# A change to a kernel

A Trainium2 kernel in raw Bass. Each change is traced through the code before it is run; then its result is given, and at the end why.

## The inputs

From the reference program:

~~~python
kernel_name = 'mk_gnn_ffn_d2_gnn_r8_2f459b'
~~~

The reference program's inputs, by name, type and shape:

~~~text
x: float32 [6250, 256]
src: int32 [200000]
dst: int32 [200000]
L0_gnn_W: float32 [256, 256]
L0_gnn_attn_l: float32 [4, 64]
L0_gnn_attn_r: float32 [4, 64]
L0_gnn_bias: float32 [256]
L0_ffn_gate_w: float32 [256, 8]
L0_ffn_gate_b: float32 [8]
L0_ffn_w1: float32 [8, 256, 1024]
L0_ffn_b1: float32 [8, 1024]
L0_ffn_w2: float32 [8, 1024, 256]
L0_ffn_b2: float32 [8, 256]
L1_gnn_W0: float32 [256, 256]
L1_gnn_b0: float32 [256]
L1_gnn_g0: float32 [256]
L1_gnn_bt0: float32 [256]
L1_gnn_W1: float32 [256, 256]
L1_gnn_b1: float32 [256]
L1_gnn_g1: float32 [256]
L1_gnn_bt1: float32 [256]
L1_ffn_Wr: float32 [256, 8]
L1_ffn_br: float32 [8]
L1_ffn_ln_g: float32 [8, 256]
L1_ffn_ln_b: float32 [8, 256]
L1_ffn_W1: float32 [8, 256, 1024]
L1_ffn_b1: float32 [8, 1024]
L1_ffn_W2: float32 [8, 1024, 256]
L1_ffn_b2: float32 [8, 256]
~~~

## The kernel

This version passes the check below. Parts that the changes do not touch are left out, as marked.

~~~python
import math
from contextlib import ExitStack
import numpy as np
import concourse.bass as bass
from concourse import mybir
F32 = mybir.dt.float32
I32 = mybir.dt.int32
BF16 = mybir.dt.bfloat16
F16 = mybir.dt.float16
F32R = mybir.dt.float32r
ALU = mybir.AluOpType
ACT = mybir.ActivationFunctionType
AX_X = mybir.AxisListType.X
RMAX = bass.bass_isa.ReduceOp.max
P = 128
D = 256
# ... lines 17 to 20 left out
TB = 7
# ... lines 22 to 27 left out
EB = 256
NB = math.ceil(E / EB)
NBP = NB + 2
UN = 16
GS = 8
RB = 4
# ... lines 34 to 41 left out
assert UN % GS == 0 and GS % RB == 0 and UN % (2 * NS) == 0
PCH = math.ceil(PAIRS / P)
PCOL = PCH * P
AW = 264
GW = D + HEADS
# ... lines 47 to 87 left out
assert NVB * VB == NBP * EB and NVB <= P
assert KEYS <= 512 and BP % OR == 0 and UW >= PG and UNITS % UR == 0
assert NG * TB == NT
CT = 7
NC = NT // CT
CW = CT * P
assert NC * CT == NT and NC % 2 == 1
def wait(eng, sem, value):
    if isinstance(value, int) and value <= 0:
        return
    eng.wait_ge(sem, value)
# ... lines 99 to 104 left out
        self.eng, self.sem, self.n = eng, sem, 0
# ... lines 106 to 109 left out
def build(nc, x, src, dst, g0_w, g0_al, g0_ar, g0_bias, f0_gw, f0_gb, f0_w1, f0_b1, f0_w2, f0_b2,
# ... lines 111 to 114 left out
    src_cols = nc.dram_tensor("src_cols", [P, PCOL * 2], I32).ap()
    dst_cols = nc.dram_tensor("dst_cols", [P, PCOL * 2], F32).ap()
    near_rows = nc.dram_tensor("near_rows", [PAIRS * EB], F16).ap()
    table0 = nc.dram_tensor("table0", [NT * P, AW], F32).ap()
    counts = nc.dram_tensor("counts", [VT * P, AT], F16).ap()
# ... lines 120 to 125 left out
    with ExitStack() as ctx:
# ... lines 127 to 130 left out
        def sem(name):
            taken.append(nc.alloc_semaphore(name=name))
            return taken[-1]
        def reuse_semaphores():
            nc.clear_and_free_semaphores(taken)
            taken.clear()
# ... lines 137 to 148 left out
        acc = acc_flat.rearrange("p (t d) -> p t d", t=NT)
        acc_x = room(AW)
        src_sb = room(PCOL * 2).bitcast(I32)
        dst_sb = room(PCOL * 2)
        onehot = room(GS * EB).rearrange("p (u j n) -> p u j n", u=GS, j=2)
        got = room(GS * 2 * AW).rearrange("p (u j n) -> p u j n", u=GS, j=2)
        msg = room(RB * 2 * AW).rearrange("p (u j n) -> p u j n", u=RB, j=2)
# ... lines 156 to 172 left out
        assert send_at + 2 * 2 * TB * RW <= ARENA
        zeros_at = (NT + 1) * AW + 4 * PCOL + GS * EB + 2 * GS * AW + 2 * RB * AW + P
        parts = nc.alloc_sbuf_tensor_at("parts", [P, NT * 2 * D], F32R, offset=arena_at).ap()
        ring_at = NT * 2 * D
        a_ring = arena[:, ring_at:ring_at + AT // 2].bitcast(F16).rearrange("p (c n) -> p c n", c=NC)
# ... lines 178 to 185 left out
        iota_n = sb("iota_n", [P, P])
        rings = sb("rings", [P, TB * (D + AW)])
        y_ring = rings[:, 0:TB * D].rearrange("p (t d) -> p t d", t=TB)
        yt_ring = sb("yt_ring", [P, 3, D])
        stage_flat = rings[:, TB * D:]
        stage = stage_flat.rearrange("p (t d) -> p t d", t=TB)
        onehot_t = stage_flat[:, 0:TR * P].bitcast(BF16).rearrange("p (u e) -> p u e", u=TR)
        near_bc = dst_sb[:, 0:NS * EB].bitcast(F16).rearrange("p (s u e) -> p s u e", s=NS, u=2)
        hmid = rings[:, 0:2 * FF].rearrange("p (s c n) -> p s c n", s=2, c=FC)
        x_in = rings[:, 2 * FF:2 * FF + 2 * RW].rearrange("p (s d) -> p s d", s=2)
        y_at = 2 * FF + 2 * RW
        y_out = rings[:, y_at:y_at + 2 * D].rearrange("p (s d) -> p s d", s=2)
        y_near = rings[:, y_at + 2 * D:y_at + 3 * D]
        y_mask = rings[:, y_at + 3 * D:y_at + 4 * D].bitcast(I32)
        y_zero = rings[:, y_at + 4 * D:y_at + 4 * D + 1]
        ticket = rings[:, y_at + 4 * D + 1:y_at + 4 * D + 5].rearrange("p (s n) -> p s n", s=2)
        spare = rings[:, y_at + 4 * D + 5:y_at + 4 * D + 6]
        assert y_at + 4 * D + 6 <= TB * (D + AW)
# ... lines 204 to 209 left out
        assert used[0] <= wgcn_at
        a_wide = sb("a_wide", [P, 2 * CW], F32R)
        centre, total, squares = (rings[:, n * D:(n + 1) * D] for n in range(3))
        own_row = rings[:, 3 * D:5 * D].rearrange("p (u d) -> p u d", u=2)
        square = rings[:, 5 * D:7 * D].rearrange("p (u d) -> p u d", u=2)
# ... lines 215 to 228 left out
        idx_ring = sb("idx_ring", [P, 2 * GS], I32)
# ... lines 230 to 239 left out
        def pair_of(i, u):
            return UN // 2 * i + u // 2 + HALF * (u % 2)
# ... lines 242 to 246 left out
        with nc.Block() as block:
            @block.gpsimd
            def _(pool):
# ... lines 250 to 258 left out
                link(pool.iota(iota_n[:, :], pattern=[[1, P]], base=0, channel_multiplier=0,
# ... lines 260 to 294 left out
        def count_plan():
# ... lines 296 to 299 left out
            block16 = tmp(AT).bitcast(F16).rearrange("p (u a n) -> p u a n", u=2, a=NT)
            lanes16 = tmp(P * LB // 2).bitcast(F16).rearrange("p (n u) -> p n u", u=LB)
            bcols16 = tmp(BCOL // 2).bitcast(F16)
            both = tmp(VT * P // 2)
            kcols16 = both[:, 0:BCOL // 2].bitcast(F16)
# ... lines 305 to 314 left out
            assert at[0] <= NT * AW
            at[0] = (NT + 1) * AW + 4 * PCOL
            onehot_at = at[0]
            onehot16 = onehot.rearrange("p u j n -> p (u j n)").bitcast(BF16).rearrange(
                "p (u j n w) -> p u j n w", u=GS, j=2, w=2)
            tmp(GS * EB + GS * 2 * AW)
            msg_at = at[0]
            oh_b = onehot.rearrange("p u j n -> p (u j n)")[:, 0:OR * P // 2].bitcast(BF16).rearrange(
# ... lines 323 to 332 left out
            assert 2 * BCOL <= AT
# ... lines 334 to 336 left out
            assert max(at[0], gat_at) <= er_at
            ptab = arena[0:1, ARENA - BP:].bitcast(I32)
            assert ARENA - BP >= lists_end
            piota, bad = rings[:, 0:BCOL], rings[:, 0:BCOL]
            blank = rings[:, BCOL:BCOL + KEYS // 2].bitcast(BF16)
            keys16 = rings[:, BCOL + KEYS // 2:BCOL + KEYS // 2 + KB * KEYS // 2].bitcast(F16).rearrange(
                "p (n u) -> p n u", u=KB)
            assert BCOL + (KB + 1) * KEYS // 2 <= TB * (D + AW)
# ... lines 345 to 352 left out
            assert ROWS[-1][2] > 0 and 512 * len(ROWS) >= BCOL
# ... lines 354 to 357 left out
            def count_dve(dve):
# ... lines 359 to 367 left out
                    link(dve.tensor_tensor(later[0:NVB, :, :],
                                           iota_n[0:NVB, :].unsqueeze(1).broadcast_to([NVB, VT, P]),
                                           th_t[0:NVB, :].unsqueeze(2).broadcast_to([NVB, VT, P]), ALU.is_ge))
# ... lines 371 to 403 left out
                    link(dve.tensor_copy(lanes16, iota_n[:, :].unsqueeze(2).broadcast_to([P, P, LB])))
# ... lines 405 to 425 left out
                    pe.wait_ge(v_, mark["last"])
                    for h in range(4):
                        last = pe.matmul(psum[h][:, 0:Q], ones[0:1, :], last_f[:, h * Q:(h + 1) * Q],
                                         start=True, stop=True)
                    last.then_inc(pe_, 1)
                    pe.wait_ge(v_, mark["later"])
                    for t in range(VT):
                        last = pe.matmul(psum[4][:, t:t + 1], later[0:NVB, t, :], ones16[0:NVB, :],
                                         start=True, stop=True)
                    last.then_inc(pe_, 1)
                    pe.wait_ge(v_, mark["ind"])
                    def counted(g):
                        return (ones16 if g else first16)[0:height(g), :]
                    for k in range(BK):
                        for g in range(WG):
                            last = pe.matmul(psum[5][:, k:k + 1], ind[0:height(g), g, k * P:(k + 1) * P], counted(g),
                                             start=(g == 0), stop=(g == WG - 1))
                    last.then_inc(pe_, 1)
                    pe.wait_ge(v_, mark["real"])
                    for b, n, w in ROWS:
                        for g in range(WG):
                            pe.matmul(psum[b][0:1, 0:w], counted(g), ind[0:height(g), g, 512 * n:512 * n + w],
                                      start=(g == 0), stop=(g == WG - 1))
                    for g in range(WG):
                        last = pe.matmul(psum[4 if g < 4 else 7][0:1, (g % 4) * P:(g % 4 + 1) * P], pstart[:, g:g + 1],
                                         ident[:, :], start=True, stop=True)
                    last.then_inc(pe_, 1)
            def count_rows(pool):
                    link = Chain(pool, c_)
                    def count(out, pattern, step):
                        link(pool.iota(out, pattern=pattern, base=0, channel_multiplier=step,
                                       allow_small_or_imprecise_dtypes=True))
                    count(crow, [[1, NVB], [0, VB // CH]], 0)
                    count(pnum, [[0, 1]], 1)
                    count(vlow, [[P, VT]], 0)
                    count(wnum, [[P, WG]], 1)
                    count(wlow, [[WIN * P, WG]], WIN)
                    count(pcol, [[P, BK]], 1)
                    count(piota, [[1, BCOL]], 0)
                    count(kiota, [[1, KEYS]], 0)
            def fetch_pairs(pool):
                    for k in range(BK):
                        for a, table in ((src_i, src_pad), (dst_i, dst_pad)):
                            pool.indirect_dma_start(out=by_pair(a)[:, k, :], out_offset=None,
                                                    in_=table.rearrange("(b e) -> b e", e=CH),
                                                    in_offset=bass.IndirectOffsetOnAxis(ap=cidx[:, k:k + 1], axis=0)
                                                    ).then_inc(g_, 16)
                    pool.wait_ge(g_, 32 * BK)
            def attend():
# ... lines 475 to 482 stand in the diff
                s_ld = {u: sem(f"{tag}_ld{u}") for u in KEPT}
                s_keep = [sem(f"{tag}_keep{r}") for r in range(GS)]
# ... lines 485 to 493 stand in the diff
                mark_at = [(4 + u % 2) * 512 + 511 for u in range(UN)]
                banks_w = [psum[u % 2][:, 0:2 * HEADS].rearrange("p (j h) -> p j h", j=2) for u in range(UN)]
                assert mw < 512
                def cook_dve(dve):
                    link = Chain(dve, v_)
                    link(dve.tensor_copy(rel, dst_i))
                    link(dve.tensor_tensor(by_pair(rel), by_pair(rel),
                                           lowcol.unsqueeze(2).broadcast_to([P, BK, CH]), ALU.subtract))
                    link(dve.tensor_scalar(bf_i, src_i, P - 1, None, ALU.bitwise_and))
                    link(dve.tensor_copy(bf, bf_i))
                    link(dve.tensor_scalar(src_i, src_i, ~127, None, ALU.bitwise_and))
                    link(dve.tensor_copy(srcf, src_i))
                    link(dve.scalar_tensor_tensor(out=srcf, in0=srcf, scalar=WIN / P, in1=rel,
                                                  op0=ALU.mult, op1=ALU.add))
                    link(dve.tensor_scalar(bad, rel, float(WIN), None, ALU.is_ge))
                    link(dve.scalar_tensor_tensor(out=bad, in0=rel, scalar=0.0, in1=bad, op0=ALU.is_lt, op1=ALU.add))
                    link(dve.scalar_tensor_tensor(out=srcf, in0=bad, scalar=8192.0, in1=srcf,
                                                  op0=ALU.mult, op1=ALU.add))
                    mark["pairs"] = link.n
                    link(dve.memset(blank, 0.0))
                    link(dve.tensor_copy(keys16, kiota.unsqueeze(2).broadcast_to([P, KEYS, KB])))
                    mark["cooked"] = link.n
                    dve.tensor_scalar(near16, dst_sb, 16384.0, None, ALU.min).then_inc(s_near, 1)
                    for n in range(2 * BK):
                        k, a = n // 2, n % 2
                        dve.wait_ge(pe_, 1 + n)
                        dve.tensor_scalar((kcols16, bcols16)[a][:, k * P:(k + 1) * P], psum[n % 8][:, 0:P], 16384.0, None,
                                          ALU.min).then_inc(t_, 1)
                def cook_pe(pe):
                    pe.wait_ge(v_, mark["pairs"])
                    for n in range(2 * BK):
                        k, a = n // 2, n % 2
                        if n >= 8:
                            pe.wait_ge(t_, n - 7)
                        pe.transpose(psum[n % 8][:, 0:P], by_pair((srcf, bf)[a])[:, k, :],
                                     ident[:, :]).then_inc(pe_, 1)
                hot, done, copied, zeroed = (sem("fill_" + n) for n in ("hot", "done", "copied", "zeroed"))
                clear = sem("clear")
                stored = [sem(f"fill_stored{u}") for u in range(2)]
                by_bank = psum_all[:, :].rearrange("p (b n) -> p b n", b=8)
                def unit(u):
                    r = u % UR
                    return by_bank[:, UW * r:UW * (r + 1), 0:KEYS]
                def load_many(eng, table, lo, n, low, high, why=None):
                    return nc.values_load_multi_w_load_instructions(
                        table[0:1, lo:lo + n], engines=(eng,), min_val=low, max_val=high,
                        skip_runtime_bounds_check_because=why)[1]
                def fill_dve(dve):
                        dve.wait_ge(t_, 2 * BK)
                        for p in range(BP):
                            if p % LB == 0:
                                if p >= OR:
                                    dve.wait_ge(done, (p - OR + LB) // PG)
                                dve.tensor_tensor(oh_b[:, p // LB % (OR // LB), :, :], lanes16,
                                                  bcols16[:, p:p + LB].unsqueeze(1).broadcast_to([P, P, LB]), ALU.is_equal)
                            if p % KB == 0:
                                last = dve.tensor_tensor(oh_k[:, p // KB % (OR // KB), :, :], keys16,
                                                         kcols16[:, p:p + KB].unsqueeze(1).broadcast_to([P, KEYS, KB]),
# ... lines 552 to 556 left out
                        dve.memset(arena[:, AT:(NT + 1) * AW], 0.0).then_inc(clear, 1)
# ... lines 558 to 578 left out
                def fill_act(act):
# ... lines 580 to 584 left out
                        for u in range(UR):
                            act.wait_ge(t_, 2 * BK)
                            act.copy(unit(u), blank.unsqueeze(1).broadcast_to([P, UW, KEYS])).then_inc(zeroed, 1)
                        for u in range(UNITS):
# ... lines 589 to 594 left out
                            act.copy(block16[:, t % 2, :, j * UW * WIN:(j + 1) * UW * WIN].rearrange(
                                         "p a (b v) -> p b a v", b=UW),
                                     unit(u).rearrange("p b (a v) -> p b a v", v=WIN)).then_inc(copied, 1)
                            if u + UR < UNITS:
                                act.wait_ge(copied, u + 1)
                                act.copy(unit(u), blank.unsqueeze(1).broadcast_to([P, UW, KEYS])).then_inc(zeroed, 1)
# ... lines 601 to 605 left out
                        act.copy(acc_flat[:, 0:AT], blank[:, 0:1].broadcast_to([P, AT])).then_inc(clear, 1)
                def final(i):
                    return isinstance(i, int) and i == STEPS - 1
# ... lines 609 to 616 left out
                        skip_runtime_bounds_check_because="four tile numbers, each a count of at most NT, in six bits each")[1]
                    return lambda u: eng.snap((words[u // 4] // (1 << (6 * (u % 4)))) % 64)
                def fetch(pool, r, pair, landed):
                        for j in range(2):
                            pool.indirect_dma_start(out=got[:, r, j, :], out_offset=None, in_=table0,
                                                    in_offset=bass.IndirectOffsetOnAxis(
                                                        ap=src_sb[:, 2 * pair + j:2 * pair + j + 1], axis=0)
                                                    ).then_inc(landed, 16)
                def fetch_edges(pool):
                        for n in range(NKEPT):
                            turn, r = divmod(n, GS)
                            i, k = divmod(n, len(KEPT))
                            wait(pool, s_st[r], 16 * turn)
                            fetch(pool, r, pair_of(i, KEPT[k]), s_keep[r])
                        for i in range(STEPS):
                            for u in LIVE:
                                if i == 0 and u < GS:
                                    pool.wait_ge(s_st[u], 16 * stores[u])
                                else:
                                    pool.wait_ge(s_m, UN * i + u - GS + 1)
                                fetch(pool, u % GS, pair_of(i, u), s_g[u])
                def keep_sp(sp):
                        for n in range(NKEPT):
                            turn, r = divmod(n, GS)
                            sp.wait_ge(s_keep[r], 32 * (turn + 1))
                            sp.dma_start(edge_rows[n * EB:(n + 1) * EB, :].rearrange("(j p) d -> p j d", p=P),
                                         got[:, r, :, :]).then_inc(s_st[r], 16)
                        for r in range(GS):
                            sp.wait_ge(s_st[r], 16 * stores[r])
                def walk_sp(sp):
                        def load(i, u):
                            wait(sp, s_m, UN * i + u - GS + 1)
                            row = (len(KEPT) * i + KEPT.index(u)) * EB
                            sp.dma_start(got[:, u % GS, :, :], edge_rows[bass.ds(row, EB), :].rearrange(
                                "(j p) d -> p j d", p=P)).then_inc(s_ld[u], 16)
                        def load_row(i, v):
                            wait(sp, s_t, UN * i + 2 * (v - NS) + 2)
                            at_ = (UN // 2 * i + v) * 2 * EB
                            sp.dma_start(near_bc[:, v % NS, :, :].rearrange("p u e -> p (u e)"),
                                         near_rows[bass.ds(at_, 2 * EB)].partition_broadcast(P)).then_inc(s_row[v % NS], 16)
                        sp.wait_ge(s_near, 1)
                        for v in range(2):
                            load_row(0, v)
                        def body(i):
                            for u in range(UN):
                                if u % 2 == 0 and (u + 4 < UN or not final(i)):
                                    v = u // 2 + 2
                                    load_row(i + v // (UN // 2), v % (UN // 2))
                                if u in KEPT:
# ... lines 666 to 676 stand in the diff
                            act.wait_ge(s_z, n + 1)
                            act.activation(z, z, ACT.Relu, scale=-1.0).then_inc(s_low, 1)
                            act.wait_ge(s_low, n + 1)
                            wait(act, s_m, n - 1)
                            act.activation(banks_w[u], z, ACT.Exp, scale=-1.0).then_inc(s_w, 1)
                            wait(act, s_a, n - RB + 1)
                            act.activation(msg[:, u % RB, :, D:GW], z, ACT.Exp, scale=-1.0).then_inc(s_den, 1)
                        def collect(i, u, t):
                            n = UN * i + u
# ... lines 686 to 693 stand in the diff
                        def body(i):
                            tile = tiles_of(act, i * (UN // 4), UN // 4, mybir.EngineType.Activation, tpack_acc)
# ... lines 696 to 710 stand in the diff
                            dve.wait_ge(s_row[v % NS], 16 * (UN // 2 // NS * i + v // NS + 1))
                            wait(dve, s_b, UN * i + u - TR + 1)
                            dve.tensor_scalar(onehot_t[:, u % TR, :], near_bc[:, v % NS, u % 2, :], number[:, 0:1], None,
                                              ALU.is_equal).then_inc(s_t, 1)
                        def score_sum(i, u):
                            zsum = zt[:, u % RB, :, :]
                            dve.wait_ge(s_b, UN * i + u + 1)
                            wait(dve, s_den, UN * i + u - RB + 1)
                            dve.tensor_reduce(zsum, banks_e[u].rearrange("p j k h -> p j h k"), AX_X,
                                              ALU.add).then_inc(s_c, 1)
                        def score_left(i, u):
                            zsum = zt[:, u % RB, :, :]
                            dve.wait_ge(s_c, 2 * (UN * i + u) + 1)
                            if u in KEPT:
                                dve.wait_ge(s_ld[u], 16 * (i + 1))
                            else:
                                dve.wait_ge(s_g[u], 32 * (i + 1))
                            dve.tensor_tensor(zsum, zsum, got[:, u % GS, :, D:AW], ALU.add).then_inc(s_c, 1)
                        def score_max(i, u):
                            dve.wait_ge(s_c, 2 * (UN * i + u) + 2)
                            dve.tensor_tensor(zt[:, u % RB, :, 0:4], zt[:, u % RB, :, 0:4], zt[:, u % RB, :, 4:8],
                                              ALU.max).then_inc(s_z, 1)
                        def messages(i, u):
                            dve.wait_ge(s_w, UN * i + u + 1)
                            wait(dve, s_a, UN * i + u - RB + 1)
                            dve.tensor_tensor(
                                msg[:, u % RB, :, 0:D].rearrange("p j (h d) -> p j h d", h=HEADS),
                                got[:, u % GS, :, 0:D].rearrange("p j (h d) -> p j h d", h=HEADS),
# ... lines 739 to 745 stand in the diff
                            if u < RB + 1:
                                make_onehot(0, u)
                        for u in range(3):
                            score_sum(0, u)
                            score_left(0, u)
                            score_max(0, u)
                        messages(0, 0)
                        def body(i):
                            for u in range(UN):
                                ahead = (u + 3 < UN or not final(i)) and (i + (u + 3) // UN, (u + 3) % UN)
                                if ahead:
                                    score_sum(*ahead)
                                if u + 1 < UN or not final(i):
                                    messages(i + (u + 1) // UN, (u + 1) % UN)
                                if ahead:
                                    score_left(*ahead)
                                if u + RB + 1 < UN or not final(i):
                                    make_onehot(i + (u + RB + 1) // UN, (u + RB + 1) % UN)
                                if ahead:
                                    score_max(*ahead)
                                if u + TR - 2 < UN or not final(i):
                                    make_turned(i + (u + TR - 2) // UN, (u + TR - 2) % UN)
                        steps(dve, body)
                        dve.wait_ge(s_acc, PAIRS)
                        shared = dve.value_load(tpack[0:1, PAIRS // 4 - 1:PAIRS // 4], min_val=0, max_val=(1 << 24) - 1)
                        cell = arena[:, bass.ds(dve.snap((shared // (1 << 12)) % 64) * AW, mw)]
                        dve.tensor_tensor(cell, cell, acc_x[:, 0:mw], ALU.add)
                def walk_pe(pe):
                        def spread(i, u, t):
                            pe.wait_ge(s_t, UN * i + u + 1)
                            wait(pe, s_z, UN * i + u - 1)
                            for j in range(2):
                                last = pe.matmul(banks_e[u][:, j, :, :].rearrange("p k h -> p (k h)"),
                                                 onehot_t[:, u % TR, j * P:(j + 1) * P],
                                                 arena16[:, bass.ds(t * 24 + parts_at, 24)], start=True, stop=True)
                            last.then_inc(s_b, 1)
                        def add_up(i, u, other):
# ... lines 783 to 789 stand in the diff
                            for j in range(2):
                                last = pe.matmul(banks_a[u][:, 0:mw], onehot[:, u % GS, j, :], msg[:, u % RB, j, 0:mw],
                                                 start=False, stop=False, skip_group_check=True)
                            last.then_inc(s_a, 1)
                        pe.wait_ge(copied, UNITS)
                        pe.wait_ge(s_one, 1)
                        early = pe.value_load(tpack[0:1, 0:1], min_val=0, max_val=(1 << 24) - 1)
                        for u in range(4):
                            spread(0, u, pe.snap((early // (1 << (6 * u))) % 64))
                        def body(i):
                            some = UN // 4 - (1 if final(i) else 0)
                            tile = tiles_of(pe, i * (UN // 4) + 1, some, mybir.EngineType.PE, tpack)
                            flags = pe.value_load(fresh[0:1, bass.ds(i, 1)], min_val=0, max_val=(1 << UN) - 1)
                            for u in range(UN):
                                add_up(i, u, pe.snap((flags // (1 << u)) % 2))
                                if u + 4 < UN or not final(i):
                                    spread(i + (u + 4) // UN, (u + 4) % UN, tile(u))
                        steps(pe, body)
                with nc.Block() as block:
                    @block.vector
                    def _(dve):
                        cook_dve(dve)
                        fill_dve(dve)
                        walk_dve(dve)
                    @block.gpsimd
                    def _(pool):
                        fetch_edges(pool)
                    @block.sync
                    def _(sp):
                        keep_sp(sp)
                        walk_sp(sp)
                    @block.tensor
                    def _(pe):
                        cook_pe(pe)
                        fill_pe(pe)
                        walk_pe(pe)
                    @block.scalar
                    def _(act):
                        fill_act(act)
                        walk_act(act)
            return count_sp, count_rows, count_dve, count_pe, fetch_pairs, attend
        last_i = acc_flat[0:1, 0:NBP].bitcast(I32)
        last_f = acc_flat[0:1, NBP:2 * NBP]
        below = acc_flat[0:P, 2 * NBP:3 * NBP]
        raw = acc_flat[:, 0:2 * PCH * EB].bitcast(I32).rearrange("p (a k e) -> p a k e", a=2, k=PCH)
        cooked = acc_flat[:, 0:2 * PCH * EB].rearrange("p (a k e) -> p a k e", a=2, k=PCH)
        base = 2 * PCH * EB
        assert base >= 3 * NBP
        tlow = acc_flat[:, base:base + 1]
        tnum = acc_flat[:, base + 1:base + 2]
        pstart = acc_flat[:, base + 2:base + 3]
        piota = acc_flat[:, base + 8:base + 8 + PCOL]
        trow = acc_flat[0:1, base + 8:base + 8 + PCOL]
        ind = acc_flat[:, base + 8 + PCOL:base + 8 + 2 * PCOL]
        trow2 = acc_flat[0:1, base + 8 + PCOL:base + 8 + PCOL + PAIRS + 4]
        b2 = base + 8 + 2 * PCOL
# ... lines 846 to 852 left out
        assert b2 + 64 + PAIRS // 4 + PAIRS <= AT + P * LB // 2
        near_st = ind.bitcast(F16).rearrange("p (k e) -> p k e", k=PCH)
# ... lines 855 to 862 left out
        with nc.Block() as block:
# ... lines 864 to 885 left out
            def _(pool):
# ... lines 887 to 891 left out
                link(pool.iota(piota, pattern=[[1, PCOL]], base=0, channel_multiplier=0,
# ... lines 893 to 904 left out
            def _(dve):
# ... lines 906 to 924 left out
                for h in range(2):
                    link(dve.tensor_copy(trow[:, h * (PCOL // 2):(h + 1) * (PCOL // 2)],
                                         psum[3 + h][0:1, 0:PCOL // 2]))
# ... lines 928 to 957 left out
                assert half == STEPS
# ... lines 959 to 976 left out
            def _(pe):
# ... lines 978 to 986 left out
                for h in range(2):
                    last = pe.matmul(psum[3 + h][0:1, 0:PCOL // 2], tile_one[0:NT, 0:1],
                                     ind[0:NT, h * (PCOL // 2):(h + 1) * (PCOL // 2)], start=True, stop=True)
# ... lines 990 to 1032 left out
        def project(tag, width, w_sb, rows_of, evac, load, n_load, before=None, n_before=0, store=None, gather=None):
            s = {n: sem(tag + "_" + n) for n in ("w", "y", "t", "yt", "f", "e", "b", "q", "h", "n")}
            s["out"] = [sem(f"{tag}_out{u}") for u in range(TB)]
            with nc.Block() as block:
# ... lines 1037 to 1059 left out
                def _(act):
# ... lines 1061 to 1064 left out
                    def transposed(i, u):
# ... lines 1066 to 1068 left out
                        act.copy(yt_ring[:, TURN[u], :], psum[TURN[u]][:, 0:D]).then_inc(s["yt"], 1)
# ... lines 1070 to 1146 left out
        def dense_walk(tag, bias, g, bt, wipe):
            a_in, o_pe, o_v, o_r, o_c, o_acc, o_blank, o_wiped, o_k, o_d, o_s, o_sq, o_first, o_mean, o_clear = (
                sem(tag + "_" + n) for n in ("bias", "pe", "v", "r", "c", "acc", "blank", "wiped",
                                             "k", "d", "s", "sq", "first", "mean", "clear"))
            wipe_to = expert_flat.rearrange("(p i j c) -> p i j c", p=P, i=VT // 2, j=4)
            s_a = [sem(f"{tag}_a{c}") for c in range(NC)]
            o_cv, o_used, o_h = (sem(tag + "_" + n) for n in ("cv", "used", "h"))
# ... lines 1154 to 1157 left out
            assert 4 * P + ZCOL <= TB * AW
# ... lines 1159 to 1164 left out
            with nc.Block() as block:
                @block.sync
                def _(sp):
# ... lines 1168 to 1170 left out
                    def body(i):
                        for u in range(2):
                            t = 2 * i + u
                            for c in range(NC):
                                wait(sp, o_cv, NC * (t - 1) + c + 1)
                                sp.dma_start(a_ring[:, c, :],
                                             counts[bass.ds(t * P, P), c * CW:(c + 1) * CW]).then_inc(s_a[c], 16)
                        if wipe:
                            wait(sp, o_blank, 1)
                            sp.dma_start(wipe_to[:, bass.ds(i, 1), :, :].rearrange("p i j c -> p (i j) c"),
                                         blank.unsqueeze(1).broadcast_to([P, 4, ZCOL])).then_inc(o_wiped, 16)
# ... lines 1182 to 1217 left out
                def _(act):
                    def widen(t, u, c):
                        act.wait_ge(s_a[c], 16 * t + 16)
                        wait(act, o_used, NC * t + c - 1)
                        w = (u + c) % 2
                        act.copy(a_wide[:, w * CW:(w + 1) * CW], a_ring[:, c, :]).then_inc(o_cv, 1)
                    def upper_sum(t, u):
                        act.wait_ge(o_used, NC * t + NC)
                        wait(act, o_v, t)
                        act.copy(upper, psum[u][:, 0:D]).then_inc(o_h, 1)
# ... lines 1228 to 1231 left out
                    def body(i):
                        for u in range(2):
                            t = 2 * i + u
                            early = isinstance(t, int)
                            for c in range(NC):
                                widen(t, u, c)
# ... lines 1238 to 1245 left out
                def _(dve):
                    flat = real_of[:, :, :].rearrange("p k t -> p (k t)")
                    def choose(r, u):
                        wait(dve, o_r, r - 1)
                        dve.tensor_scalar(pick[:, u, 0, :], iota_n[:, :], flat[:, bass.ds(r, 1)], None, ALU.is_equal)
                        dve.tensor_scalar(pick[:, u, 1, :], iota_n[:, :], flat[:, bass.ds(r + VT + 1, 1)], None,
# ... lines 1252 to 1304 left out
        def own_peaks():
# ... lines 1306 to 1308 left out
            hot, low = onehot[:, 0, :, :], onehot[:, 1, :, :]
# ... lines 1310 to 1313 left out
            with nc.Block() as block:
# ... lines 1315 to 1330 left out
                def _(dve):
                    def pair(n, own_, t):
# ... lines 1333 to 1338 left out
                        link(dve.tensor_tensor(hot, iota_n[:, :].unsqueeze(1).broadcast_to([P, 2, P]),
                                               dst_sb[:, bass.ds(2 * own_, 2)].unsqueeze(2).broadcast_to([P, 2, P]),
                                               ALU.is_equal))
                        link(dve.tensor_scalar(low, hot, FMAX, -FMAX, ALU.mult, ALU.add))
                        dve.wait_ge(f_g, 32 * n + 32)
                        for j in range(2):
                            for h in range(HEADS):
                                link(dve.scalar_tensor_tensor(
                                    out=masked[:, j, h, :], in0=hot[:, j, :],
                                    scalar=got[:, 0, j, D + h:D + h + 1], in1=low[:, j, :],
# ... lines 1349 to 1357 left out
                    with dve.If(is_wide(dve)):
# ... lines 1359 to 1361 left out
                        with dve.Fori(0, STEPS) as i:
                            for w in range(UN // 4):
                                word = dve.value_load(tpack[0:1, bass.ds(UN // 4 * i + w, 1)],
                                                      min_val=0, max_val=(1 << 24) - 1)
                                for u in range(4):
                                    pair(UN * i + 4 * w + u, pair_of(i, 4 * w + u),
# ... lines 1368 to 1392 left out
        def gat_out_act(act, s, i, u):
# ... lines 1394 to 1396 left out
            act.copy(er_flat[:, bass.ds(k * 8, HEADS)], psum[3 + TURN[u]][:, GW:AW])
            act.copy(stage[:, u, 0:GW], psum[3 + TURN[u]][:, 0:GW]).then_inc(s["e"], 1)
# ... lines 1399 to 1418 left out
        with nc.Block() as block:
# ... lines 1420 to 1425 left out
            def _(dve):
# ... lines 1427 to 1435 left out
                link(dve.tensor_copy(peak, small[:, 8:12].unsqueeze(1).broadcast_to([P, NT, HEADS])))
        own_peaks()
        b_v = sem("b_v")
        with nc.Block() as block:
            @block.vector
            def _(dve):
                link = Chain(dve, b_v)
                er, low = er_u[:, :, 0:4], er_u[:, :, 4:8]
# ... lines 1444 to 1446 left out
                link(dve.scalar_tensor_tensor(out=low, in0=er, scalar=0.2, in1=peak, op0=ALU.mult, op1=ALU.subtract))
# ... lines 1448 to 1455 left out
        class Attended:
# ... lines 1457 to 1465 left out
            def vector_start(self, dve):
                link = Chain(dve, self.set)
                den = acc[:, :, D:GW]
                link(dve.tensor_scalar(den, den, 1e-30, None, ALU.max))
                link(dve.reciprocal(den, den))
                link(dve.tensor_scalar(lnt[:, 3, :], acc[:, :, GW], 1.0, None, ALU.add))
# ... lines 1472 to 1476 left out
            def vector_first(self, dve, g):
                lo, hi = g * TB, (g + 1) * TB
                a, xs = acc[:, lo:hi, 0:D], xres[:, lo:hi, :]
                ah = a.rearrange("p t (h d) -> p t h d", h=HEADS)
                dve.tensor_tensor(ah, ah, acc[:, lo:hi, D:GW].unsqueeze(3).broadcast_to([P, TB, HEADS, HD]),
                                  ALU.mult).then_inc(self.bias, 1)
                dve.wait_ge(self.bias, 2 * g + 1)
                dve.tensor_tensor(a, a, self.bias_row.unsqueeze(1).broadcast_to([P, TB, D]),
# ... lines 1485 to 1502 left out
            def scalar(self, act, g):
# ... lines 1504 to 1507 left out
                act.activation(half, acc[:, g * TB:(g + 1) * TB, 0:D], ACT.Relu, scale=-1.0).then_inc(self.exp, 1)
                act.wait_ge(self.exp, 2 * g + 1)
                act.activation(half, half, ACT.Exp, scale=-1.0).then_inc(self.exp, 1)
        class Normed:
# ... lines 1512 to 1522 left out
            def vector_first(self, dve, g):
                a = xres[:, g * TB:(g + 1) * TB, :]
                dve.tensor_tensor(a, a, scaled_g.unsqueeze(1).broadcast_to([P, TB, D]), ALU.mult).then_inc(self.mul, 1)
                dve.wait_ge(self.mul, 2 * g + 1)
                dve.tensor_tensor(a, a, scaled_b.unsqueeze(1).broadcast_to([P, TB, D]), ALU.add).then_inc(self.mul, 1)
# ... lines 1528 to 1538 left out
        def serve(tag, choices, cap, region, gate, gate_bias, w2, make):
            s_w, s_w2, s_keep, s_y, s_t, s_yt, s_f, s_v, s_a, s_hit, s_pre, s_row, s_slot, s_bn, s_var, s_root, s_ln = (
                sem(tag + "_" + n) for n in ("w", "w2", "keep", "y", "t", "yt", "f", "v", "a", "hit", "pre", "row",
                                             "slot", "bn", "var", "root", "ln"))
# ... lines 1543 to 1555 left out
            oh = [grid() for _ in range(choices)]
# ... lines 1557 to 1563 left out
            assert at[0] <= TB * AW
            scale2, shift2 = lnt[:, 3, :], lnt[:, 4, :]
            def over_e(a):
                return a.unsqueeze(2).broadcast_to([P, TB, NE])
            def over_t(a):
                return a.unsqueeze(1).broadcast_to([P, TB, NE])
# ... lines 1570 to 1575 left out
            with nc.Block() as block:
                @block.sync
                def _(sp):
                    sp.dma_start(gate_w[:, :, :], gate.rearrange("(c k) n -> k c n", c=KC)).then_inc(s_w, 16)
                    sp.dma_start(gate_b[:, :], gate_bias.partition_broadcast(P)).then_inc(s_w, 16)
# ... lines 1581 to 1597 left out
                def _(act):
                    def gate_in(t):
# ... lines 1600 to 1603 left out
                        else:
                            wait(act, s_t, t - TB + 1)
# ... lines 1606 to 1616 left out
                    def turned(t):
                        act.wait_ge(s_t, t + 1)
                        wait(act, s_f, t - 2)
                        act.copy(yt_ring[:, t % 3, :], psum[t % 3][:, 0:D]).then_inc(s_yt, 1)
# ... lines 1621 to 1629 left out
                    for g in range(NG):
                        lo = g * TB
                        for u in range(TB):
# ... lines 1633 to 1635 left out
                            if u == 2 and g:
                                act.wait_ge(s_hit, 2 * g - 1)
                                act.activation(probs, probs, ACT.Exp).then_inc(s_a, 1)
# ... lines 1639 to 1647 left out
                    act.activation(probs, probs, ACT.Exp).then_inc(s_a, 1)
                @block.tensor
                def _(pe):
                    pe.wait_ge(s_w, 32)
                    def turn(t):
# ... lines 1653 to 1657 left out
                        last.then_inc(s_t, 1)
# ... lines 1659 to 1666 left out
                    def counted(g):
# ... lines 1668 to 1670 left out
                        pe.matmul(into[:, 1:TB + 1, :], all16[:, :], chosen[:, 0:1, :].broadcast_to([P, TB, NE]),
                                  start=True, stop=False)
                        pe.matmul(into[:, 1:TB, :], tri16[:, :], chosen[:, 1:TB, :], start=False, stop=False)
                        for v in range(1, TB):
                            last = pe.matmul(into[:, v + 1:TB + 1, :], all16[:, :],
                                             chosen[:, v:v + 1, :].broadcast_to([P, TB - v, NE]),
# ... lines 1677 to 1687 left out
                def _(dve):
# ... lines 1689 to 1731 left out
                    def choose(g):
                        dve.wait_ge(s_a, g + 1)
# ... lines 1734 to 1736 left out
                        for k in range(choices):
# ... lines 1738 to 1741 left out
                            link(dve.tensor_tensor(oh[k], over_t(iota_m), over_e(red), ALU.is_equal))
                            if k + 1 < choices:
                                link(dve.scalar_tensor_tensor(out=probs, in0=oh[k], scalar=-4.0, in1=probs,
                                                              op0=ALU.mult, op1=ALU.add))
                            if g == NG - 1:
                                link(dve.tensor_tensor(oh[k], oh[k], over_e(valid[:, NT - TB:NT]), ALU.mult))
                        if choices == 1:
                            dve.tensor_copy(chosen, oh[0]).then_inc(s_hit, 1)
                        else:
                            dve.tensor_tensor(chosen, oh[0], oh[1], ALU.add).then_inc(s_hit, 1)
                    def slots(g):
# ... lines 1753 to 1762 left out
                        for k in range(choices):
# ... lines 1764 to 1766 left out
                            if cap:
                                link(dve.tensor_tensor(oh[k], oh[k], within, ALU.mult))
                            if cap or g == NG - 1:
                                link(dve.reduce_sum(m, oh[k], AX_X))
                            link(dve.tensor_tensor(t0, oh[k], place, ALU.mult))
# ... lines 1772 to 1815 left out
                    link(dve.tensor_tensor(reach, iota_n[0:1, :].unsqueeze(1).broadcast_to([1, NE - 1, P]),
                                           start[0:1, 1:NE].unsqueeze(2).broadcast_to([1, NE - 1, P]), ALU.is_ge))
                    link(dve.reduce_sum(te, reach.rearrange("p e n -> p n e"), AX_X))
                    link(dve.tensor_copy(tile_e[:, :], te))
                    link(dve.tensor_tensor(reach, reach, gap[0:1, 0:NE - 1].unsqueeze(2).broadcast_to([1, NE - 1, P]),
                                           ALU.mult))
                    link(dve.reduce_sum(te, reach.rearrange("p e n -> p n e"), AX_X))
                    link(dve.tensor_tensor(te, te, iota_n[0:1, :], ALU.add))
# ... lines 1824 to 1840 left out
        def experts(tag, tiles, w1, b1, b2, func, affine):
            s_w, s_b, s_bt, s_t, s_x, s_h, s_hm, s_y, s_yo, s_go, s_p, s_c, s_k = (
                sem(tag + "_" + n) for n in ("w", "b", "bt", "t", "x", "h", "hm", "y", "yo", "go", "p", "c", "k"))
# ... lines 1844 to 1861 left out
            with nc.Block() as block:
                @block.sync
                def _(sp):
                    sp.dma_start(raw[0:NE * FC, 0:P], b1.rearrange("e (c k) -> (e c) k", k=P)).then_inc(s_b, 16)
                    if affine:
                        for a, v in enumerate(affine):
                            sp.dma_start(raw[0:NE * KC, P * (a + 1):P * (a + 2)],
                                         v.rearrange("e (c k) -> (e c) k", k=P)).then_inc(s_b, 16)
                    sp.dma_start(b2_bc, b2.rearrange("e d -> (e d)").partition_broadcast(P)).then_inc(s_w, 16)
# ... lines 1871 to 1906 left out
                def _(dve):
                    dve.wait_ge(s_w, 16)
# ... lines 1909 to 1915 left out
                    def rows_in(k, u):
                        dve.wait_ge(s_t, k + 1)
# ... lines 1918 to 1929 left out
                    def keep(k, u):
                        wait(dve, s_c, links * (k - 1))
                        dve.wait_ge(s_in[u], 8 * (k - u) + 16)
                        dve.tensor_copy(ticket[:, u, :], x_in[:, u, D:RW]).then_inc(s_p, 1)
                    def rows_out(k, u):
                        at = [0]
                        def link(ins):
                            ins.then_inc(s_c, 1)
                            at[0] += 1
                            dve.wait_ge(s_c, links * k + at[0])
# ... lines 1940 to 1950 left out
                        if clean:
                            link(dve.tensor_tensor(y_mask, y, y, ALU.not_equal))
                            dve.sem_inc(s_k, 1)
                            link(dve.copy_predicated(y, y_mask, y_zero.broadcast_to([P, D])))
# ... lines 1955 to 1958 left out
                        assert at[0] == links
# ... lines 1960 to 1993 left out
                def _(pe):
                    pe.wait_ge(s_b, 16 * n_raw)
# ... lines 1996 to 2001 left out
                    pe.wait_ge(s_w, 16)
                    def turn(k, u):
# ... lines 2004 to 2007 left out
                        last.then_inc(s_t, 1)
# ... lines 2009 to 2063 left out
        def batch_stats(tag, apart):
            s_m, s_v, s_sq = (sem(tag + "_" + n) for n in ("m", "v", "sq"))
            to_g, to_b = (scaled_g, scaled_b) if apart else (bn_g, bn_b)
            mu, var = stage[:, 0, 0:D], stage[:, 1, 0:D]
            with nc.Block() as block:
                @block.vector
                def _(dve):
                    link = Chain(dve, s_v)
                    dve.wait_ge(s_m, 1)
# ... lines 2073 to 2087 left out
                def _(pe):
                    pe.matmul(psum[0][:, 0:D], ones[:, :], total, start=True, stop=True)
                    pe.matmul(psum[1][:, 0:D], ones[:, :], squares, start=True, stop=True).then_inc(s_m, 1)
# ... lines 2091 to 2132 left out
~~~

## The check

Each version is built for the chip and then run in the instruction-level simulator with its race detector on. The run must end, and the outputs must be finite and agree with the reference within bounds. A version can fail by a data race, a semaphore race, a deadlock, NaN or inf, wrong values, a read of memory that it has not written, or a refusal by the build. The simulator fills memory that was never written with NaN and refuses most reads of bytes that still belong to an earlier tile.

## Change 1, to the kernel above

~~~diff
--- before.py
+++ after.py
@@ -475,8 +475,8 @@
                 v_, pe_, t_ = (sem("cook_" + n) for n in ("v", "pe", "t"))
                 mark = {}
                 tag, gw, mw = "gat_walk", AW, MW
-                s_oh, s_t, s_b, s_z, s_w, s_den, s_m, s_a, s_acc, s_c, s_one, s_low, s_up, s_near, s_lanes = (
-                    sem(tag + "_" + n) for n in ("oh", "t", "b", "z", "w", "den", "m", "a", "acc", "c", "one", "low", "up",
+                s_oh, s_t, s_b, s_z, s_w, s_den, s_m, s_a, s_acc, s_c, s_one, s_low, s_near, s_lanes = (
+                    sem(tag + "_" + n) for n in ("oh", "t", "b", "z", "w", "den", "m", "a", "acc", "c", "one", "low",
                                                  "near", "lanes"))
                 s_row = [sem(f"{tag}_row{r}") for r in range(NS)]
                 s_g = {u: sem(f"{tag}_g{u}") for u in LIVE}
@@ -485,9 +485,7 @@
                 s_st = [sem(f"{tag}_st{r}") for r in range(GS)]
                 stores = [len(range(r, NKEPT, GS)) for r in range(GS)]
                 near16 = rings[:, 0:PCOL].bitcast(F16)
-                pair_lanes = rings[:, PCOL:PCOL + P].bitcast(F16).rearrange("p (n j) -> p n j", j=2)
-                hot16 = rings[:, PCOL + P:PCOL + P + RB * P].bitcast(BF16).rearrange("p (r n j) -> p r n j", r=RB, j=2)
-                assert PCOL + P + RB * P <= TB * D
+                lanes_two = rings[:, PCOL:PCOL + P].bitcast(F16).rearrange("p (j n) -> p j n", j=2)
                 zt = small[:, :].rearrange("p (u j h) -> p u j h", u=RB, j=2)
                 banks_e = [psum[2 + u % 2][:, 0:48].rearrange("p (j k h) -> p j k h", j=2, k=3) for u in range(UN)]
                 banks_a = [psum[4 + 2 * (u % 2)] for u in range(UN)]
@@ -666,11 +664,6 @@
                                     load(i, u)
                         steps(sp, body)
                 def walk_act(act):
-                        def widen(i, u):
-                            n = UN * i + u
-                            act.wait_ge(s_oh, n + 1)
-                            wait(act, s_a, n - GS + 1)
-                            act.copy(onehot[:, u % GS, :, :], hot16[:, u % RB, :, :].rearrange("p n j -> p j n")).then_inc(s_up, 1)
                         def weights(i, u):
                             n = UN * i + u
                             z = zt[:, u % RB, :, 0:4]
@@ -686,8 +679,6 @@
                             act.wait_ge(s_a, n + 1)
                             wait(act, s_acc, n)
                             act.copy(arena[:, bass.ds(t * AW, mw)], banks_a[u][:, 0:mw]).then_inc(s_acc, 1)
-                        for u in range(RB):
-                            widen(0, u)
                         for u in range(2):
                             weights(0, u)
                         act.wait_ge(clear, 2)
@@ -696,15 +687,13 @@
                             for u in range(UN):
                                 if u + 2 < UN or not final(i):
                                     weights(i + (u + 2) // UN, (u + 2) % UN)
-                                if u + RB < UN or not final(i):
-                                    widen(i + (u + RB) // UN, (u + RB) % UN)
                                 collect(i, u, tile(u))
                         steps(act, body)
                 def walk_dve(dve):
                         def make_onehot(i, u):
-                            wait(dve, s_up, UN * i + u - RB + 1)
-                            dve.tensor_tensor(hot16[:, u % RB, :, :], pair_lanes,
-                                              near16[:, bass.ds(2 * pair_of(i, u), 2)].unsqueeze(1).broadcast_to([P, P, 2]),
+                            wait(dve, s_a, UN * i + u - GS + 1)
+                            dve.tensor_tensor(onehot[:, u % GS, :, :], lanes_two,
+                                              near16[:, bass.ds(2 * pair_of(i, u), 2)].unsqueeze(2).broadcast_to([P, 2, P]),
                                               ALU.is_equal).then_inc(s_oh, 1)
                         def make_turned(i, u):
                             v = u // 2
@@ -739,7 +728,7 @@
                                 banks_w[u].unsqueeze(3).broadcast_to([P, 2, HEADS, HD]),
                                 ALU.mult).then_inc(s_m, 1)
                         dve.memset(msg[:, :, :, GW:AW], 1.0).then_inc(s_one, 1)
-                        dve.tensor_copy(pair_lanes, iota_n[:, :].unsqueeze(2).broadcast_to([P, P, 2])).then_inc(s_lanes, 1)
+                        dve.tensor_copy(lanes_two, iota_n[:, :].unsqueeze(1).broadcast_to([P, 2, P])).then_inc(s_lanes, 1)
                         dve.wait_ge(s_lanes, 1)
                         for u in range(TR - 2):
                             make_turned(0, u)
@@ -783,7 +772,7 @@
                             n = UN * i + u
                             pe.wait_ge(s_m, n + 1)
                             pe.wait_ge(s_den, n + 1)
-                            pe.wait_ge(s_up, n + 1)
+                            pe.wait_ge(s_oh, n + 1)
                             wait(pe, s_acc, n - 1)
                             pe.matmul(psum_all[:, bass.ds(other * 512 + mark_at[u], 1)], ident16[:, :], ident16[:, 0:1],
                                       start=True, stop=True, skip_group_check=True)
~~~

### Trace

**Step 1. Hunks, in order.**
- Semaphore list: `s_up` and its name "up" go. Both sides of the unpacking lose one entry, leaving 14 targets and 14 names.
- Views: `pair_lanes` [P,128,2] becomes `lanes_two` [P,2,128] over the same `rings[:, PCOL:PCOL + P]`. `hot16` and its assert go.
- `walk_act`: `widen` goes, with its waits on `s_oh` and `s_a`, its write of `onehot` and its increment of `s_up`.
- ACT prologue: four `widen` calls go.
- ACT body and `make_onehot`: the body call goes. DVE writes `onehot[:, u % GS]` directly and waits on `s_a` instead of `s_up`.
- DVE prologue: the copy fills `lanes_two`.
- `add_up`: the wait moves from `s_up` to `s_oh`.

**Step 2. Does the new compare have the right shape and values?** `lanes_two` has P fp32 words, which are 256 fp16 elements, exactly 2 × 128. The copy reads `iota_n[:, :].unsqueeze(1)` broadcast to [P,2,P], so lane [j,n] is n. `near16[:, bass.ds(2 * pair_of(i, u), 2)]` is [P,2], and `.unsqueeze(2)` repeats each value over n. Output [j,n] is therefore lane n equal to near j. The old code made [n,j] and rearranged it to [j,n], so the matmul's `onehot[:, u % GS, j, :]` receives the same matrix. Integers 0 to 127 are exact in fp16, and the cap 16384 matches no lane.

**Step 3. Are the operands legal?** Both inputs are fp16 in SBUF and the output is a four-byte SBUF view. The Trainium skill's VectorE page computes in FP32 internally and converts operands as streams, so 0.0 and 1.0 are exact in the wider output. Both inputs start at partition 0, so the different-quadrant hang does not arise. `own_peaks` also writes the `onehot` view with a DVE `tensor_tensor`. No operand touches PSUM.

**Step 4. Are the inputs written first?** `near16` is written in `cook_dve` with `.then_inc(s_near, 1)`. No printed `s_near` wait by DVE itself precedes its use, but many DVE instructions with waits on other engines lie between. In particular `dve.wait_ge(t_, 2 * BK)` in `fill_dve` requires later DVE instructions to have completed. `lanes_two` is closed by `dve.wait_ge(s_lanes, 1)` directly after its copy. That copy reuses the old `pair_lanes` bytes at the same point.

**Step 5. Slot reuse during the walk.** With n = UN·i + u, DVE waits `s_a >= n - 7`. The first reuse is n = 8 into slot 0, which waits for `s_a >= 1`, so the last matmul of pair 0 is done. Middle trip n = 20 uses slot 4 and waits for 13, so pair 12 is done. The last pair, PAIRS − 1, waits for PAIRS − 8, again its predecessor in the slot. The increment hangs on the last of the two matmuls, and matmuls complete in order. This closes reuse in the walk.

**Step 6. Readiness for PE.** `add_up(n)` waits `s_oh >= n + 1`. DVE issues onehots as 0 to 4, then n + 5 in body trip n, one increment each. Pair 0 needs 1, pair 20 needs 21, the last needs PAIRS. The final guard `u + RB + 1 < UN` stops after u = 10, where pair 15 of the last step is made. No count is short, and only DVE increments this semaphore.

**Step 7. Can the new wait close a cycle?** Before body trip n makes onehot n + 5, DVE waits for `s_a >= n - 2`. The preceding `messages(n + 1)` already waits for `s_a >= n + 1 - 4 + 1 = n - 2`. The new wait is no stronger. `add_up(n - 3)` needs messages n − 3, weights n − 3 and onehot n − 3, all issued earlier. ACT now has fewer waits. The first five onehots have non-positive targets. In body trip 0 the target is −2. The removed ACT widen had −3 there through the same `wait` helper, so the expression kind is not new. No cycle appears.

**Step 8. Which orderings disappear with `s_up`?** PE used to learn through it that ACT had left the fill. PE's `spread` still follows `pe.wait_ge(copied, UNITS)`, and `add_up` waits `s_den`, which ACT raises after `fill_act`. DVE used it to protect `hot16`, which no longer exists. DVE's `zsum` writes wait on `s_b` and `s_den`; `banks_w` uses `s_w` and `s_m`; `msg` uses `s_a`; the final cell uses `s_acc`. ACT's first `weights` waits `s_z`, and its collect follows `act.wait_ge(clear, 2)` and `s_a`. No remaining printed access depended on the removed link alone.

**Step 9. What did the onehot bytes hold before the walk?** `oh_b` is a view of `onehot`, read by PE in the fill. Formerly ACT wrote `onehot` only after `fill_act` had copied every unit. Now DVE writes slots 0 to 4 in its prologue, before `score_sum(0, 0)` waits on `s_b`. Could a fill matmul still read `oh_b`? The loop's printed wait is `dve.wait_ge(done, (p - OR + LB) // PG)`, which leaves the last OR blocks unwaited. `make_turned` waits `s_row`, and SP's loads depend on `s_near` and the kept rows, not on the fill. So the printed lines do not order these accesses.

**Step 10. How much weight does that gap bear?** The lines between the fill loop and the `memset` of the arena, and the rest of the fill, are left out, so a final `done` wait is neither shown nor excluded. One printed fact bears on it: `walk_dve` begins with `dve.memset(msg[:, :, :, GW:AW], 1.0)` in the passing code. The fill's scratch is handed out from `msg_at`, immediately after onehot and got, and the definition of `oh_k` is among the omitted lines there. If `oh_k` lies over `msg`, that memset already needs PE finished, and the same wait would cover `oh_b`. This supports safety without proving it.

**Step 11. Later users and names.** `pair_lanes`, `hot16` and `s_up` have no remaining printed use. `own_peaks` uses `onehot` in an earlier Block. The removed ring space had no replacement tenant, and no allocation grows.

**Step 12. Weighing.** Values, shapes, counts, slot reuse and progress all close. The riskiest new access is the early DVE write of `onehot` slots 0 to 4 against fill matmuls on `oh_b`. Its closing line is not printed, so a data race is the main alternative. Within the walk, `wait(dve, s_a, UN * i + u - GS + 1)` closes the write and `pe.wait_ge(s_oh, n + 1)` closes the read. The forecast is a pass, with that reservation.

Verdict before the run: it passes the check (chance of passing: 71 in 100).

### Result

The version failed with a data race.

~~~text
RaceCondition: Single-core race (core 0)
WRITE(rings) without proper synchronization with prior op READ(rings) which is Activation instruction #599, but this WRITE is only synchronized with Activation instructions through #597.
Prior Instruction I-38237 : ACT TensorCopy wait:S[fill_stored1]>=400 out=[dt.float32@arena_set:[[30720, 128], [1, 6272]]] in=[dt.bfloat16@rings_set+4864:[[7280, 128], [0, 6272]]]  update:S[clear]++1
Current Instruction I-5772 : DVE TensorScalarPtr wait:S[gat_walk_row2]>=16 out=[dt.bfloat16@rings_set+4864:[[7280, 128], [1, 256]]] in=[dt.float16@arena_set+31264:[[61440, 128], [1, 256]], dt.float32@number_set:[[49, 128], [1, 1]]] op0=AluOpType.is_equal reverse0=False op1=AluOpType.bypass reverse1=False apply_transpose=False is_tensor_scalar_addr=False is_scalar_tensor_tensor=False is_tensor_tensor_scan=False negate_second_output=False  update:S[gat_walk_t]++1
~~~

## Trying a fix

The prior access is ACT's final `clear` copy, which reads one column of `blank`. The current WRITE is DVE's `make_turned`. Both sit at rings element 4864 in two-byte units, so word 2432. `onehot_t` begins at word TB·D = 1792 with 128 words per slot, hence slot 5: `make_turned(0, 5)`, whose row semaphore is `gat_walk_row2`. Previously `make_onehot(0, 4)`, immediately before it, waited `s_up >= 1`, and ACT's first `widen` followed `fill_act`. Its replacement target on `s_a` is -3, so nothing waits. Step 8 credited that link only with `hot16`. DVE needs ACT's fill finished before its prologue reuses scratch. A wait for both `clear` increments supplies this; placed before the loop it also covers `onehot` slots 0 to 4, which lie over `oh_b`.

~~~diff
--- before.py
+++ after.py
@@ -731,4 +731,5 @@
                         dve.tensor_copy(lanes_two, iota_n[:, :].unsqueeze(1).broadcast_to([P, 2, P])).then_inc(s_lanes, 1)
                         dve.wait_ge(s_lanes, 1)
+                        dve.wait_ge(clear, 2)
                         for u in range(TR - 2):
                             make_turned(0, u)
~~~

The printed increments of `clear` are one by DVE's arena memset and one by ACT's copy, so a count of 2 includes the read of `blank`. ACT also copied every unit earlier, after the fill matmuls. The wait could close a cycle only if `fill_act` needed DVE's walk prologue; the passing kernel already made DVE wait there for ACT's widen. Left-out increments or another lost ordering remain small risks. A pass is likely. Chance of passing: 90 in 100.

The patched version passed the check.

The pass confirms that DVE's prologue lacked the order behind ACT's fill; the patched version was not run on a chip. The wait cures the fault, and orders more than the reported pair needs: `make_turned` for u = 0 to 4 stays below `blank` and needed no wait on its account. "which lie over `oh_b`" is true only as far as the left-out `OR` reaches, and that ACT copied every unit "after the fill matmuls" rests on left-out waits.

## Why change 1 failed

The deciding rule comes from the Trainium skill's overview: engines run independently and are ordered only through semaphores. Before the change, the increment of `s_up` by `widen(0, 0)`, behind `fill_act` in ACT's in-order queue, protected slot 5. A chip is exposed too: a 0/1 compare result could replace the zero that ACT is spreading over the accumulator (not run).

The trace in hindsight. Step 8 went wrong: "DVE used it to protect `hot16`, which no longer exists", and "No remaining printed access depended on the removed link alone." It listed semaphores inside the walk but never asked which DVE writes followed the prologue's first real `s_up` wait. Printed code showed that `make_onehot(0, 4)` had the target 1, that `widen(0, 0)` followed `fill_act`, and that `blank` and `onehot_t` are both views of `rings`. That they meet at slot 5 hangs on the left-out `BCOL` and `TR`; the message supplies it. Step 7 saw that the first five targets become non-positive, but used this only against deadlock.

Step 9 sensed the lost order between fill and walk but looked at PE reading `oh_b`, other bytes and another reader. The message does not report that pair. Step 12 called those onehot writes the riskiest access, so the forecast missed the actual one.

To carry over. When a change removes a cross-engine wait, start at the first trip where its target was positive, list everything the signalling engine had issued or itself waited for before that increment, and check each later access of the waiting engine that touches the same bytes, where one of the two is a write, or in PSUM the same bank and quadrant, reads included, for another order that remains, including views of a shared scratch buffer left from an earlier phase.
